# A change to a kernel

A Trainium2 kernel in raw Bass. Each change is traced through the code before it is run; then its result is given, and at the end why.

## The inputs

The reference program's inputs, by name, type and shape:

~~~text
x: float32 [32, 64, 256]
cond_64: float32 [32, 64]
mask_BxS_bf1: bool [32, 64]
L0_cond_g_norm: float32 [256]
L0_cond_Wq: float32 [256, 1024]
L0_cond_Wkv: float32 [256, 128]
L0_cond_q_scale: float32 [64]
L0_cond_k_scale: float32 [64]
L0_cond_null_attn_bias: float32 [16]
L0_cond_w0: float32 [1, 256]
L0_cond_b0: float32 [256]
L0_cond_g0: float32 [256]
L0_cond_w1: float32 [256, 256]
L0_cond_b1: float32 [256]
L0_cond_g1: float32 [256]
L0_cond_w2: float32 [256, 16]
L0_cond_b2: float32 [16]
L0_cond_Wout: float32 [1024, 256]
L0_cond_g_out: float32 [256]
L0_attn_Wq: float32 [256, 256]
L0_attn_Wk: float32 [256, 256]
L0_attn_Wv: float32 [256, 256]
L0_attn_Wo: float32 [256, 256]
L0_attn_decay_logit: float32 []
L0_attn_out_scale: float32 []
L0_cond2_wt: float32 [8, 256]
L0_cond2_wg: float32 [8, 64]
L0_cond2_w_gate: float32 [8, 256, 128]
L0_cond2_w_up: float32 [8, 256, 128]
L0_cond2_w_down: float32 [8, 128, 256]
L0_cond2_sw_gate: float32 [256, 256]
L0_cond2_sw_up: float32 [256, 256]
L0_cond2_sw_down: float32 [256, 256]
L0_ffn_W1: float32 [256, 1024]
L0_ffn_b1: float32 [1024]
L0_ffn_W2: float32 [1024, 256]
L0_ffn_b2: float32 [256]
~~~

## The kernel

This version passes the check below. Parts that the changes do not touch are left out, as marked.

~~~python
import concourse.bass as bass
from concourse import mybir
from contextlib import ExitStack
F32 = mybir.dt.float32
F32R = mybir.dt.float32r
U32 = mybir.dt.uint32
I32 = mybir.dt.int32
U8 = mybir.dt.uint8
ALU = mybir.AluOpType
ACT = mybir.ActivationFunctionType
AX_X = mybir.AxisListType.X
P = 128
B, S, D = (32, 64, 256)
T = B * S
NT = T // P
KD = D // P
H, DH = (16, 64)
HP = H // 2
NK = S + 1
QKV = H * DH + 2 * DH
NB3 = 3
QB = QKV // NB3
QH = QB // DH
PB = QH // 2
E, M = (8, 128)
# ... lines 26 to 31 left out
TG = GT // P
SB = GT // S
BATCHES = ((0, 8), (8, 8))
# ... lines 35 to 44 left out
BANK = 512
LATE = FB + E + B + KD * E
def adaln_attention_ffn(nc, a, out):
    ctx = ExitStack()
    with ctx:
        def sb(name, shape, dt=F32, scope=ctx):
            return scope.enter_context(nc.sbuf_tensor(name, shape, dt))
        xs = sb('xs', [P, NT, D])
        ident = sb('ident', [P, P])
# ... lines 54 to 87 left out
        with ExitStack() as first:
            def s1(name, shape, dt=F32):
                return sb(name, shape, dt, first)
# ... lines 91 to 93 left out
            wout_h = s1('wout_h', [P, HP, D], F32R)
            wout_l = s1('wout_l', [P, HP, D], F32R)
# ... lines 96 to 100 left out
            bias = s1('bias', [P, H, NK])
            biasm = s1('biasm', [P, H, NK])
            mneg = s1('mneg', [P, NT, NK])
            decay = s1('decay', [P, P])
            colsc = s1('colsc', [P, 32])
            half = s1('half', [P, H + 1])
# ... lines 107 to 112 left out
            xn = s1('xn', [P, D])
            xnT_h = s1('xnT_h', [P, KD, P], F32R)
            xnT_l = s1('xnT_l', [P, KD, P], F32R)
            sq = s1('sq', [P, H + 1, DH])
            ss = s1('ss', [P, H + 1])
            sc = s1('sc', [P, H + 1])
            rn = s1('rn', [P, H + 1])
# ... lines 120 to 127 stand in the diff
            mx = s1('mx', [P, H])
            pe = s1('pe', [P, H, NK])
            den = s1('den', [P, H])
            rden = s1('rden', [P, H])
            pr = s1('pr', [P, H * S])
# ... lines 133 to 139 left out
            with ExitStack() as early2:
# ... lines 141 to 146 left out
                w2p = s2('w2p', [P, KD, H])
                relT = s2('relT', [H, 2 * DH])
                goutr = s2('goutr', [P, D])
                nulls = s2('nulls', [P, 2 * DH + H])
                nkB, nullb, nvr = nulls[:, 0:DH], nulls[:, DH:DH + H], nulls[0:2, DH + H:2 * DH + H]
                nksq = s2('nksq', [P, DH])
                mask_u = s2('mask_u', [P, NT, S], U8)
                zeros = s2('zeros', [P, 2, 2, P])
            pT_h = s1('pT_h', [P, HP, P], F32R)
            pT_l = s1('pT_l', [P, HP, P], F32R)
            oT_h = s1('oT_h', [P, HP, P], F32R)
            oT_l = s1('oT_l', [P, HP, P], F32R)
# ... lines 159 to 180 left out
        with ExitStack() as routing:
            lg = sb('lg', [P, NT, E], scope=routing)
            score = sb('score', [P, NT, E], scope=routing)
# ... lines 184 to 215 left out
        bank = [ctx.enter_context(nc.psum_tensor(f'bank{i}', [P, BANK], F32)) for i in range(8)]
        xdram = nc.dram_tensor('slot_x', (ROWS, D), F32, kind='Internal')
        ydram = nc.dram_tensor('slot_y', (SLOTS * P, D), F32, kind='Internal')
        rel_dram = nc.dram_tensor('rel_scratch', (H, S, S), F32, kind='Internal')
        sems = {}
        for n in '''ld_x0 ld_x1 ld_x2 ld_rows ld_qkv ld_q2 ld_out ld_att ld_mlp ld_cols ld_mask ld_late st_rel ld_bias ld_u ld_f st_out
                    pc vc p_const p_tables p_ln    v_zero v_null  v_ln v_hn
                    v_rawqkv v_lower v_fold   v_decay  v_lin
# ... lines 224 to 230 stand in the diff
                    ohs rank_t pos tab st_zero st_x ld_xq0 ld_xq1 ld_xq2 ld_xq3 st_y0 st_y1 ld_g0 ld_g1 ld_g2 ld_g3
                    bx_t bxh bxl bgu_t bg ba bh bht_t bhh bhl bdn_t by
                    gate_t up_t gs lk hw hh hl down_t p ym yv yT_t yT_h yT_l f1_t fr fh fl f2_t obuf'''.split():
            sems[n] = ctx.enter_context(nc.semaphore('s_' + n))
        counted = {}
        def upto(name):
            counted[name] = counted.get(name, 0) + 1
            return counted[name]
        def due(count):
            return max(count, 0) if isinstance(count, int) else count
        def settle(e):
            e.memset(carrier[:, :], 0.0)
        GN, GO, KSC, QSC, DLG, OSC, NKC, NVC, G0, G1, B2C, NSS, NRN, KQS, LNV, LNR, GOS, NKK, NX, MXN, ABX, EXA, LNA, LND, EX1 = (0, 2, 4, 5, 6, 7, 8, 9, 10, 12, 14, 15, 16, 17, 18, 19, 20, 22, 23, 24, 25, 26, 27, 28, 29)
# ... lines 244 to 250 stand in the diff
        SPLIT0 = 0
        def at_step(mapping, i):
            if isinstance(i, int) and i in mapping:
                mapping[i]()
        def pipeline(e, body, after={}):
            def edge(i):
                body(i, i % 2, lambda off: 0 <= i + off < NT, divmod(i - SPLIT0, 2) if i >= SPLIT0 else None)
                at_step(after, i)
# ... lines 259 to 265 left out
        def batch_of(g):
            return [b for b, (t0, n) in enumerate(BATCHES) if t0 <= g * TG < t0 + n][0]
        def batch_bank(b):
            return bank[1 if b % 2 == 0 else 0]
        def x_parts(g, k):
            h, l = (x1A_h, x1A_l) if g < 2 else (x1B_h, x1B_l)
            at_g = slice(g % 2 * GT, (g % 2 + 1) * GT)
# ... lines 273 to 281 left out
        def split_passes(e, dst, stat, mov, start, stop, **kw):
            e.matmul(dst, stat[0], mov[0], start=start, stop=False, **kw)
            e.matmul(dst, stat[0], mov[1], start=False, stop=False, **kw)
# ... lines 285 to 292 left out
        def _(e):
# ... lines 294 to 299 left out
            e.dma_start(colsc[:, 0:B2C + 1], a['cols']).then_inc(sems['ld_cols'], 16)
            e.dma_start(nulls[:, :], a['nulls'].to_broadcast([P, 2 * DH + H])).then_inc(sems['ld_cols'], 16)
            e.dma_start(raw_qkv[:, :, H * DH:QKV], kp('c_Wkv')).then_inc(sems['ld_qkv'], 16)
            e.dma_start(raw_qkv[:, :, 2 * QB:H * DH], kp('c_Wq')[:, :, 2 * QB:H * DH]).then_inc(sems['ld_qkv'], 16)
            e.dma_start(raw_qkv[:, :, 0:2 * QB], kp('c_Wq')[:, :, 0:2 * QB]).then_inc(sems['ld_q2'], 16)
# ... lines 305 to 315 left out
            for b in range(2):
                e.dma_start(bias[b * S:(b + 1) * S, :, 0:S], rel_dram.ap().rearrange('h i j -> i h j')).then_inc(sems['ld_bias'], 16)
# ... lines 318 to 335 left out
            with e.Fori(0, ZPARTS) as x:
                e.wait_ge(sems['unit'], due(x + NS))
                load_unit(gate_e, up_e, down_e, bass.ds(x, 1))
                e.dma_start(zero_v[bass.ds(x, 1), :, :, :].rearrange('c p q d -> p (c q) d'), zrow[:, :].rearrange('p (o d) -> p o d', o=1).to_broadcast([P, ROWS // P // ZPARTS, D])).then_inc(sems['st_zero'], 16)
# ... lines 340 to 374 left out
        def _(e):
            def diagonal(t, pattern, base, cm):
                return e.affine_select(out=t, in_=t, compare_op=ALU.not_equal, fill=1.0, base=base, pattern=pattern, channel_multiplier=cm)
            e.memset(half[:, :], -0.5).then_inc(sems['pc'], 1)
            e.wait_ge(sems['pc'], upto('pc'))
            e.memset(posrow[:, :], 1.0).then_inc(sems['pc'], 1)
            e.wait_ge(sems['pc'], upto('pc'))
            e.iota(posrow[0:1, 0:DH], pattern=[[-1, DH]], base=S - 1, channel_multiplier=0, allow_small_or_imprecise_dtypes=True).then_inc(sems['pc'], 1)
            e.wait_ge(sems['pc'], upto('pc'))
            e.memset(ident[:, :], 0.0).then_inc(sems['pc'], 1)
            e.wait_ge(sems['pc'], upto('pc'))
            diagonal(ident[:, :], [[-1, P]], 0, 1).then_inc(sems['pc'], 1)
            e.wait_ge(sems['pc'], upto('pc'))
            def position_norm(n):
                e.wait_ge(sems['v_ln'], due(n + 1))
                e.tensor_tensor(col(LNR, DH), col(LNV, DH), half[0:DH, 0:1], ALU.pow).then_inc(sems['p_ln'], 1)
                e.wait_ge(sems['p_ln'], upto('p_ln'))
            def constants():
                e.memset(zeros[:, :, :, :], 0.0).then_inc(sems['pc'], 1)
                e.wait_ge(sems['pc'], upto('pc'))
                before = mneg[:, 0:2, 0:S]
                e.memset(before, 1.0).then_inc(sems['pc'], 1)
                e.wait_ge(sems['pc'], upto('pc'))
                e.tensor_copy(ones[:, :].rearrange('p (a b) -> p a b', b=S), before).then_inc(sems['pc'], 1)
                e.wait_ge(sems['pc'], upto('pc'))
                e.affine_select(out=before, in_=before, compare_op=ALU.is_gt, fill=0.0, base=0, pattern=[[S, 2], [1, S]], channel_multiplier=-1).then_inc(sems['pc'], 1)
# ... lines 401 to 408 stand in the diff
                e.wait_ge(sems['pc'], upto('pc'))
            def late_constants():
                e.wait_ge(sems['ld_mask'], 16 * 1)
                e.tensor_scalar(mneg[:, :, 0:S], mask_u[:, :, :], -1.0, BIG, ALU.add, ALU.mult).then_inc(sems['pc'], 1)
                e.wait_ge(sems['pc'], upto('pc'))
                e.memset(zrow[:, :], 0.0).then_inc(sems['pc'], 1)
                e.wait_ge(sems['pc'], upto('pc'))
                e.memset(cg[:, :, :, :], 0.0).then_inc(sems['pc'], 1)
                e.wait_ge(sems['pc'], upto('pc'))
                e.memset(pair_of[:, :], 0.0).then_inc(sems['pc'], 1)
                e.wait_ge(sems['pc'], upto('pc'))
                diagonal(pair_of[:, :].rearrange('p (a b) -> p a b', b=S), [[-1, 2], [0, S]], 0, 1).then_inc(sems['pc'], 1)
                e.wait_ge(sems['pc'], upto('pc'))
                e.iota(iota_j[:, :], pattern=[[1, SLOTS]], base=0, channel_multiplier=0, allow_small_or_imprecise_dtypes=True).then_inc(sems['pc'], 1)
                e.wait_ge(sems['pc'], upto('pc'))
                for n in range(WORD):
                    e.memset(powers[:, :].rearrange('p (w n) -> p w n', n=WORD)[:, :, n:n + 1], float(E ** n)).then_inc(sems['pc'], 1)
                    e.wait_ge(sems['pc'], upto('pc'))
                for b in range(NB):
                    e.memset(rmask[b][:, :, :], 1.0).then_inc(sems['pc'], 1)
                    e.wait_ge(sems['pc'], upto('pc'))
                    e.memset(rmask[b][:, :, 0:1], 0.0).then_inc(sems['pc'], 1)
                    e.wait_ge(sems['pc'], upto('pc'))
                e.iota(decay[:, :], pattern=[[-1, P]], base=-1, channel_multiplier=1, allow_small_or_imprecise_dtypes=True).then_inc(sems['pc'], 1)
                e.wait_ge(sems['pc'], upto('pc'))
                e.iota(iota_e[:, :], pattern=[[1, E]], base=0, channel_multiplier=0, allow_small_or_imprecise_dtypes=True).then_inc(sems['p_const'], 1)
                e.wait_ge(sems['p_const'], upto('p_const'))
            def after_norm0():
                constants()
                position_norm(1)
                e.wait_ge(sems['v_null'], 1)
                e.tensor_tensor(col(NRN), col(NSS), half[:, 0:1], ALU.pow).then_inc(sems['p_tables'], 1)
# ... lines 441 to 453 stand in the diff
            def first_bias():
                e.wait_ge(sems['ld_bias'], 16 * 2)
                mask_bias(0)
            after_keys = {0: first_bias}
            def after_first_scores():
# ... lines 459 to 461 left out
                e.wait_ge(sems['v_rawqkv'], due(NB3))
            def mask_decay():
                e.wait_ge(sems['a_decay'], 3)
                e.affine_select(out=decay[:, :], in_=decay[:, :], compare_op=ALU.is_gt, fill=0.0, base=0, pattern=[[-1, P]], channel_multiplier=1).then_inc(sems['pc'], 1)
                e.wait_ge(sems['pc'], upto('pc'))
                e.memset(decay[S:P, 0:S], 0.0).then_inc(sems['p_tables'], 1)
                e.wait_ge(sems['p_tables'], upto('p_tables'))
            def after_second_scores():
                e.wait_ge(sems['v_lower'], 1)
            def mask_bias(i):
                e.wait_ge(sems['sim'], due(NB3 * i))
                e.tensor_tensor(biasm[:, :, :], bias[:, :, :], (mneg[:, i:i + 1, :] if isinstance(i, int) else mneg[:, bass.ds(i, 1), :]).to_broadcast([P, H, NK]), ALU.add).then_inc(sems['biasm'], 1)
            def split_unit(u):
                e.wait_ge(sems['unit_h'], due(u + 1))
                e.tensor_tensor(at_tile(wu_l, u), stage[:, :], at_tile(wu_h, u).bitcast(F32), ALU.subtract).then_inc(sems['unit'], 1)
# ... lines 477 to 494 stand in the diff
                    e.wait_ge(sems['pT_t'], due(2 * (i - 1)))
                    e.tensor_tensor(pr[:, :].rearrange('p (h k) -> p h k', h=H), pe[:, :, 0:S], rden[:, :].rearrange('p (h o) -> p h o', o=1).to_broadcast([P, H, S]), ALU.mult).then_inc(sems['pr'], 1)
# ... lines 497 to 502 left out
                if live(0):
                    e.wait_ge(sems['mx'], due(i + 1))
                    e.tensor_tensor(sim[:, :, :], sim[:, :, :], mx[:, :].rearrange('p (h o) -> p h o', o=1).to_broadcast([P, H, NK]), ALU.subtract).then_inc(sems['simc'], 1)
# ... lines 506 to 512 stand in the diff
                    e.wait_ge(sems['xn'], due(i + 2))
                    e.tensor_tensor(rs1[:, :], ve1[:, :], half[:, 0:1], ALU.pow).then_inc(sems['ln1_rs'], 1)
# ... lines 515 to 518 left out
            for b, (t0, n) in enumerate(BATCHES):
# ... lines 520 to 539 left out
        def _(e):
# ... lines 541 to 550 left out
            def qkv_upper(c):
                for k in range(KD):
                    last = e.activation(wqkv_h[:, k, c * QB:(c + 1) * QB], raw_qkv[:, k, c * QB:(c + 1) * QB], ACT.Copy, scale=col(GN + k))
# ... lines 554 to 562 left out
            def wout_upper():
                e.wait_ge(sems['ld_out'], 16 * 1)
                e.activation(wout_h[:, :, :], raw_out[:, :, :], ACT.Copy).then_inc(sems['a_wouth'], 1)
                e.wait_ge(sems['a_wouth'], upto('a_wouth'))
            def wvo_upper():
                e.wait_ge(sems['v_fold'], 2 + KD)
                e.activation(wvo_h[:, :, :], wvo_f[:, :, :], ACT.Copy).then_inc(sems['a_tables'], 1)
                e.wait_ge(sems['a_tables'], upto('a_tables'))
            before_squares = {-1: before_first_squares, 0: wvo_upper, NT: lambda: x_upper(1)}
            def decay_exp():
                e.wait_ge(sems['v_decay'], 1)
                e.activation(col(EXA), col(ABX), ACT.Exp, scale=-1.0).then_inc(sems['a_decay'], 1)
                e.wait_ge(sems['a_decay'], upto('a_decay'))
            def decay_log():
                e.wait_ge(sems['v_decay'], 2)
                e.activation(col(LNA), col(EX1), ACT.Ln).then_inc(sems['a_decay'], 1)
                e.wait_ge(sems['a_decay'], upto('a_decay'))
            def decay_power():
                e.wait_ge(sems['v_decay'], 3)
                e.activation(decay[:, :], decay[:, :], ACT.Exp, scale=col(LND)).then_inc(sems['a_decay'], 1)
                e.wait_ge(sems['a_decay'], upto('a_decay'))
            def wt_upper():
                e.wait_ge(sems['ld_late'], 16 * 2)
                e.activation(wt_h[:, :, :], wt_raw[:, :, :], ACT.Copy).then_inc(sems['a_tables'], 1)
# ... lines 587 to 593 stand in the diff
                if live(1):
                    e.wait_ge(sems['xnT'], due(i + 2))
                    e.wait_ge(sems['qkv'], due(NB3 * (i + 1)))
                    e.activation(xnT_h[:, :, :], bank[0][:, 0:D].rearrange('p (k t) -> p k t', k=KD), ACT.Copy).then_inc(sems['xnT_h'], 1)
                if live(-3):
                    e.wait_ge(sems['rt_t'], due(i - 2))
                    e.wait_ge(sems['vo_t'], due(i - 3))
                    e.activation(rT_h[:, :, :], bank[7][:, 0:D].rearrange('p (k t) -> p k t', k=KD), ACT.Copy).then_inc(sems['rT_h'], 1)
                if live(-1):
                    e.wait_ge(sems['av_t'], due(2 * (i - 1)))
                    for c in range(2):
                        e.wait_ge(sems['pT_t'], due(2 * (i - 1) + c + 1))
                        e.activation(pT_h[:, 4 * c:4 * c + 4, :], bank[4 + c][:, :].rearrange('p (b t) -> p b t', b=4), ACT.Copy).then_inc(sems['pT_h'], 1)
                def z_copy():
                    e.wait_ge(sems['znT_t'], due(i - 1))
                    e.wait_ge(sems['sc_t'], due(i - 2))
# ... lines 610 to 616 stand in the diff
                        e.activation(sq[:, QH * c:QH * c + n, :], bank[1 + c][:, 0:n * DH].rearrange('p (h d) -> p h d', d=DH), ACT.Square).then_inc(sems['sq'], 1)
                        if m == 1 and live(-2):
                            z_copy()
                elif live(-2):
                    z_copy()
                if live(-1):
                    e.wait_ge(sems['wo_t'], due(i - 1))
                    for b in range(2):
                        e.wait_ge(sems['av_t'], due(2 * (i - 1) + b + 1))
                        e.activation(oT_h[:, :, b * S:(b + 1) * S], bank[6 + b][:, :].rearrange('p (c t) -> p c t', c=HP), ACT.Identity, bias=col(NVC)).then_inc(sems['oT_h'], 1)
                if live(0):
                    e.wait_ge(sems['simc'], due(i + 1))
                    e.wait_ge(sems['pr'], due(i))
                    e.activation(pe[:, :, :], sim[:, :, :], ACT.Exp).then_inc(sems['pe'], 1)
                if live(1):
                    e.wait_ge(sems['av_t'], due(2 * i))
                    e.wait_ge(sems['qkv'], due(NB3 * (i + 2)))
# ... lines 634 to 639 stand in the diff
                if part is not None and part[1] == 0:
                    u = part[0]
                    e.wait_ge(sems['ld_u'], 48 * (u + 1))
                    e.activation(at_tile(wu_h, u), stage[:, :], ACT.Copy).then_inc(sems['unit_h'], 1)
            def split_dense(c):
                e.wait_ge(sems['ld_f'], 16 * (2 if c < KD else 4))
                dst = w1_h[:, c, :] if c < KD else w2_h[:, (c - KD) * 4:(c - KD) * 4 + 4, :].rearrange('p k n -> p (k n)')
                e.activation(dst, fstage[:, c % 2, :], ACT.Copy).then_inc(sems['f_h'], 1)
            def x_upper(g):
                for k in range(KD):
                    e.wait_ge(sems['x1T_t'], due(KD * g + k + 1))
                    e.activation(x_parts(g, k)[0], bank[2 + k][:, :], ACT.Copy).then_inc(sems['x1T_h'], 1)
            def router_exp(b):
                t0, n = BATCHES[b]
                e.wait_ge(sems['lgs'], due(b + 1))
                e.activation(le[:, t0:t0 + n, :], lg[:, t0:t0 + n, :], ACT.Exp, scale=0.5).then_inc(sems['ra'], 1)
            def first_x():
                e.wait_ge(sems['lg_t'], 1)
                e.activation(cg[:, :, 0, :], bank[1][0:2, 0:NT * E].rearrange('p (t e) -> p t e', e=E), ACT.Copy).then_inc(sems['cg'], 1)
# ... lines 659 to 661 left out
            def unit_gate(n):
                e.wait_ge(sems['gate_t'], due(n + 1))
                e.wait_ge(sems['lk'], due(n))
                e.activation(gs[:, :], gate_bank(n)[:, :], ACT.Copy, scale=0.01).then_inc(sems['gs'], 1)
            def unit_upper(n):
# ... lines 667 to 669 left out
                e.activation(hh[:, n % 2, :], hw[:, n % 2, :], ACT.Copy).then_inc(sems['hh'], 1)
            def shared_out(g):
                e.wait_ge(sems['down_t'], due(NS * (g + 1)))
                for c in range(2):
                    e.activation(p_all[:, g * TG + 2 * c:g * TG + 2 * c + 2, :], bank[2 + c][:, :].rearrange('p (t n) -> p t n', t=2), ACT.Copy).then_inc(sems['p'], 1)
# ... lines 675 to 691 left out
            def slot_x(s):
                e.wait_ge(sems['bx_t'], due(s + 1))
                e.wait_ge(sems['bgu_t'], due(s - 1))
                e.activation(bxT_h[:, s % 2, :, :, :].rearrange('p t k m -> p (t k m)'), bank[s % 2][:, :], ACT.Copy).then_inc(sems['bxh'], 1)
            def slot_leak(s):
                e.wait_ge(sems['bgu_t'], due(s + 1))
                e.wait_ge(sems['ba'], due(s))
                e.activation(bg[:, :, :], bank[2 + s % 2][:, :].rearrange('p (t h m) -> p t h m', t=2, h=2)[:, :, 0, :], ACT.Copy, scale=0.01).then_inc(sems['bg'], 1)
            def slot_h(s):
                e.wait_ge(sems['bht_t'], due(s + 1))
                e.wait_ge(sems['bdn_t'], due(s - 1))
                e.activation(bhT_h[:, s % 2, :, :], bank[4 + s % 2][:, 0:2 * P].rearrange('p (t m) -> p t m', t=2), ACT.Copy).then_inc(sems['bhh'], 1)
            def slot_y(s):
                e.wait_ge(sems['bdn_t'], due(s + 1))
                e.wait_ge(sems[f'st_y{s % 2}'], 16 * (s // 2))
                e.activation(yb[:, s % 2, :, :], bank[6 + s % 2][:, :].rearrange('p (t n) -> p t n', t=2), ACT.Copy).then_inc(sems['by'], 1)
            e.activation(b2hl[:, :], b2r[:, :], ACT.Copy).then_inc(sems['b2_h'], 1)
# ... lines 709 to 726 left out
            def y_upper(g):
                for k in range(KD):
                    e.wait_ge(sems['yT_t'], due(KD * g + k + 1))
                    e.wait_ge(sems['f1_t'], due(FB * g))
                    e.activation(yT_h[:, k, :], bank[k][:, :], ACT.Copy).then_inc(sems['yT_h'], 1)
# ... lines 732 to 746 left out
        def _(e):
            e.wait_ge(sems['pc'], 5)
# ... lines 749 to 768 left out
            def after_first_stats():
                e.wait_ge(sems['ld_cols'], 16 * 2)
                e.tensor_scalar(col(KQS), col(KSC), col(QSC), 8.0, ALU.mult, ALU.mult).then_inc(sems['vc'], 1)
                e.wait_ge(sems['vc'], upto('vc'))
                e.tensor_scalar(col(NX), col(DLG), -1.0, None, ALU.mult).then_inc(sems['vc'], 1)
                e.wait_ge(sems['vc'], upto('vc'))
                e.tensor_tensor(col(ABX), col(NX), col(DLG), ALU.max).then_inc(sems['v_decay'], 1)
                e.wait_ge(sems['v_decay'], upto('v_decay'))
                position_scale(0)
            def after_first_xn():
# ... lines 779 to 782 left out
                e.tensor_scalar(nvhl[:, :], nvhl[:, :].bitcast(F32), ident[0:2, 0:1], None, ALU.mult).then_inc(sems['vc'], 1)
                e.wait_ge(sems['vc'], upto('vc'))
                e.scalar_tensor_tensor(nvhl[:, :], nvf[:, :], ident[0:2, 1:2], nvhl[:, :].bitcast(F32), ALU.mult, ALU.add).then_inc(sems['vc'], 1)
# ... lines 786 to 788 left out
                e.reduce_sum(col(NSS), nksq[:, :], AX_X).then_inc(sems['vc'], 1)
                e.wait_ge(sems['vc'], upto('vc'))
                e.tensor_scalar(col(NSS), col(NSS), 1e-24, None, ALU.max).then_inc(sems['v_null'], 1)
                e.wait_ge(sems['v_null'], upto('v_null'))
                e.wait_ge(sems['pc'], 6)
# ... lines 794 to 803 left out
            def bias_table():
                e.wait_ge(sems['t_mlp'], 3)
                e.tensor_scalar(relT[:, 0:DH], bank[7][0:H, 0:DH], col(B2C, H), None, ALU.add).then_inc(sems['v_lin'], 1)
                e.wait_ge(sems['v_lin'], upto('v_lin'))
                e.wait_ge(sems['p_tables'], 1)
                e.tensor_scalar(col(NKK), col(NKC), col(NRN), col(KQS), ALU.mult, ALU.mult).then_inc(sems['v_null'], 1)
                e.wait_ge(sems['v_null'], upto('v_null'))
            before_second_sums = {-1: bias_table}
            def fold_qk():
# ... lines 813 to 816 left out
                for k in range(KD):
                    e.scalar_tensor_tensor(mqk[:, k, :], bank[7][:, k * D:(k + 1) * D], col(GO + k), goutr[:, :], ALU.mult, ALU.mult).then_inc(sems['v_fold'], 1)
                    e.wait_ge(sems['v_fold'], upto('v_fold'))
            def decay_rate():
# ... lines 821 to 823 left out
                e.tensor_scalar(col(MXN), col(NX), 0.0, None, ALU.max).then_inc(sems['vc'], 1)
                e.wait_ge(sems['vc'], upto('vc'))
                e.wait_ge(sems['a_decay'], 2)
                e.tensor_tensor(col(LND), col(LNA), col(MXN), ALU.add).then_inc(sems['vc'], 1)
                e.wait_ge(sems['vc'], upto('vc'))
                e.tensor_scalar(col(LND), col(LND), -1.0, None, ALU.mult).then_inc(sems['v_decay'], 1)
# ... lines 830 to 834 left out
            def decay_sum():
                e.wait_ge(sems['a_decay'], 1)
                e.tensor_scalar(col(EX1), col(EXA), 1.0, None, ALU.add).then_inc(sems['v_decay'], 1)
                e.wait_ge(sems['v_decay'], upto('v_decay'))
            def decay_ready():
                e.wait_ge(sems['p_tables'], 3)
            before_retrieval = {0: lambda: [fold_vo(), wout_lower()], 3: decay_ready}
            def fold_vo():
                for k in range(KD):
                    e.tensor_tensor(col(GOS + k), col(GO + k), col(OSC), ALU.mult).then_inc(sems['vc'], 1)
                    e.wait_ge(sems['vc'], upto('vc'))
                e.wait_ge(sems['t_fold'], 3)
                e.tensor_scalar(wvo_f[:, 0, :], bank[6][:, 0:D], col(GOS), None, ALU.mult).then_inc(sems['vc'], 1)
                e.wait_ge(sems['vc'], upto('vc'))
                e.tensor_scalar(wvo_f[:, 1, :], bank[6][:, D:2 * D], col(GOS + 1), None, ALU.mult).then_inc(sems['v_fold'], 1)
# ... lines 850 to 861 left out
            def layer_norm_stats(src, n, t, m, ve_ready, ve, rs_taken):
# ... lines 863 to 865 left out
                e.bn_aggr(mv[:, n, :], st6[:, n, :]).then_inc(sems[m], 1)
                e.wait_ge(sems[m], due(2 * t + 2))
# ... lines 868 to 877 stand in the diff
                    e.tensor_scalar(xn[:, :], at_tile(xs, i + 1), mv[:, 0, 0:1], rs1[:, 0:1], ALU.subtract, ALU.mult).then_inc(sems['xn'], 1)
                at_step(after_xn, i)
                if live(0):
                    e.wait_ge(sems['v_h'], due(i + 1))
                    for b, r in ((0, 0), (0, 1), (1, 0), (1, 1)):
                        at_b = (slice(r * DH, (r + 1) * DH), par, b, slice(r * DH, (r + 1) * DH))
                        last = e.tensor_tensor(vblk_l[at_b], bank[NB3][b * S:(b + 1) * S, QB - DH:QB], vblk_h[at_b].bitcast(F32), ALU.subtract)
                    last.then_inc(sems['vblk'], 1)
# ... lines 886 to 891 left out
                at_step(before_retrieval, i)
                if live(-3):
                    e.wait_ge(sems['sc_t'], due(i - 2))
                    e.wait_ge(sems['rt_t'], due(i - 3))
                    e.scalar_tensor_tensor(at[:, :], bank[7][:, 0:P], D ** (-0.5), decay[:, :], ALU.mult, ALU.mult).then_inc(sems['at'], 1)
# ... lines 897 to 906 stand in the diff
                    e.tensor_scalar(zn[:, par, :], bank[6][:, 0:D], mv[:, 1, 0:1], rs2[:, 0:1], ALU.subtract, ALU.mult).then_inc(sems['zn'], 1)
                if live(0):
                    e.wait_ge(sems['sim'], due(NB3 * (i + 1)))
                    e.reduce_max(mx[:, :], sim[:, :, :], AX_X).then_inc(sems['mx'], 1)
                at_step(before_lower, i)
# ... lines 912 to 914 left out
                if live(-1):
                    for c in range(2):
                        e.wait_ge(sems['pT_h'], due(2 * (i - 1) + c + 1))
# ... lines 918 to 927 stand in the diff
                    sums(0)
                if live(2):
                    if isinstance(i, int):
                        e.wait_ge(sems['ld_x0' if i + 2 < 2 else 'ld_x1' if i + 2 < 4 else 'ld_x2'], 16 * 1)
                    e.wait_ge(sems['xn'], due(i + 2))
                    layer_norm_stats(at_tile(xs, i + 2), 0, i + 2, 'mv1', 'ln1_ve', ve1, 'ln1_rs')
# ... lines 934 to 939 stand in the diff
                        e.scalar_tensor_tensor(oT_l[:, :, b * S:(b + 1) * S], bank[6 + b][:, :].rearrange('p (c t) -> p c t', c=HP), col(NVC), oT_h[:, :, b * S:(b + 1) * S].bitcast(F32), ALU.add, ALU.subtract).then_inc(sems['oT_l'], 1)
                if live(0):
                    e.wait_ge(sems['pe'], due(i + 1))
                    e.reduce_sum(den[:, :], pe[:, :, :], AX_X).then_inc(sems['den'], 1)
                    e.wait_ge(sems['den'], due(i + 1))
                    e.wait_ge(sems['pr'], due(i))
                    e.reciprocal(rden[:, :], den[:, :]).then_inc(sems['rden'], 1)
                if live(-3):
                    e.wait_ge(sems['vo_t'], due(i - 2))
# ... lines 949 to 963 stand in the diff
                pick = lambda w1, w2: w1[:, c, :] if c < KD else w2[:, (c - KD) * 4:(c - KD) * 4 + 4, :].rearrange('p k n -> p (k n)')
                e.tensor_tensor(pick(w1_l, w2_l), fstage[:, c % 2, :], pick(w1_h, w2_h).bitcast(F32), ALU.subtract).then_inc(sems['f_l'], 1)
# ... lines 966 to 972 left out
            def over_experts(t, n):
                return t.rearrange('p (t o) -> p t o', o=1).to_broadcast([P, n, E])
            def rlink(ins):
                ins.then_inc(sems['vc'], 1)
                e.wait_ge(sems['vc'], upto('vc'))
            def router_logits(b):
                t0, n = BATCHES[b]
                ts = slice(t0, t0 + n)
# ... lines 981 to 984 left out
            def router_top(b):
                t0, n = BATCHES[b]
                ts = slice(t0, t0 + n)
# ... lines 988 to 990 left out
                rlink(e.tensor_tensor(score[:, ts, :], le[:, ts, :], over_experts(lrec[:, ts], n), ALU.mult))
                settle(e)
                for t in range(t0, t0 + n):
                    last = e.max(top[:, t, :], score[:, t, :])
# ... lines 995 to 1005 left out
                e.tensor_tensor_scan(cs[b][:, :, :].rearrange(flat), rmask[b][:, :, :].rearrange(flat), ohs[b][:, :, :].bitcast(F32).rearrange(flat), 0.0, ALU.mult, ALU.add).then_inc(sems['ohs'], 1)
# ... lines 1007 to 1135 left out
            for g in range(G):
# ... lines 1137 to 1145 left out
                for c in range(2):
                    i = g * TG + 2 * c
                    e.wait_ge(sems['f2_c'], due(2 * g + c + 1))
                    e.tensor_tensor(p_all[:, i:i + 2, :], bank[6 + c][:, :].rearrange('p (t n) -> p t n', t=2), xs[:, i:i + 2, :], ALU.add).then_inc(sems['obuf'], 1)
        @block.tensor
        def _(e):
            e.wait_ge(sems['pc'], 5)
# ... lines 1153 to 1173 left out
            after_xnT = {-1: first_hidden}
            def first_banks(m):
                if m == 0:
                    e.wait_ge(sems['pc'], 8)
# ... lines 1178 to 1183 left out
            def after_first_projection():
# ... lines 1185 to 1199 left out
                e.wait_ge(sems['p_tables'], 2)
# ... lines 1201 to 1204 left out
            def body(i, par, live, part):
                if live(-2):
                    e.wait_ge(sems['oT_h'], due(2 * (i - 1)))
                    e.wait_ge(sems['oT_l'], due(2 * (i - 1) - 1))
                    for c in range(HP):
                        upper_passes(e, bank[6][:, 0:D], (wout_h[:, c, :], wout_l[:, c, :]), oT_h[:, c, :], c == 0)
                    e.wait_ge(sems['oT_l'], due(2 * (i - 1)))
                    for c in range(HP):
                        last = e.matmul(bank[6][:, 0:D], oT_l[:, c, :], wout_h[:, c, :], start=False, stop=c == HP - 1)
                    last.then_inc(sems['wo_t'], 1)
                if live(0):
                    e.wait_ge(sems['kn2'], due(i + 1))
                    e.wait_ge(sems['znT'], due(i - 2))
                    e.transpose(bank[0][:, 0:P], kn2[:, :, :].rearrange('p a d -> p (a d)'), ident[:, :]).then_inc(sems['kT_t'], 1)
                    e.wait_ge(sems['x1'], due(i - 3))
                    e.wait_ge(sems['uT'], due(i - 2))
                    for c in (1, 0):
                        e.wait_ge(sems['qn'], due(NB3 * i + (NB3, 2)[c]))
                        for j in range(4):
                            h = 8 * c + 2 * j
                            last = e.transpose(bank[4 + c][:, j * P:(j + 1) * P], qn[:, h:h + 2, :].rearrange('p h d -> p (h d)'), ident[:, :])
# ... lines 1226 to 1232 stand in the diff
                at_step(after_xnT, i)
                if live(-3):
                    e.wait_ge(sems['uT'], due(i - 2))
                    e.wait_ge(sems['oT_l'], due(2 * (i - 1) if live(-2) else 2 * NT))
                    for k in range(KD):
# ... lines 1238 to 1252 stand in the diff
                        last = e.matmul(bank[7][:, k * P:(k + 1) * P], zn[:, 1 - par, k * P:(k + 1) * P], at[:, :], start=True, stop=True)
                    last.then_inc(sems['rt_t'], 1)
                at_step(while_retrieving, i)
                if live(-1):
                    e.wait_ge(sems['pr'], due(i))
                    e.wait_ge(sems['qT'], due(2 * (i + 1) if live(0) else 2 * NT))
                    e.wait_ge(sems['xnT_l'], due(i + 2 if live(1) else NT))
                    for c in range(2):
                        for j in range(4):
                            h = 8 * c + 2 * j
                            last = e.transpose(bank[4 + c][:, j * P:(j + 1) * P], pr[:, h * S:(h + 2) * S], ident[:, :])
                        last.then_inc(sems['pT_t'], 1)
                def z_transpose():
                    e.wait_ge(sems['zn'], due(i - 1))
                    e.wait_ge(sems['xnT_l'], due(i + 2 if live(1) else NT))
                    for k in range(KD):
                        last = e.transpose(bank[0][:, k * P:(k + 1) * P], zn[:, par, k * P:(k + 1) * P], ident[:, :])
                    last.then_inc(sems['znT_t'], 1)
                if live(1):
                    e.wait_ge(sems['xnT_l'], due(i + 2))
                    for m, c in enumerate(BANKS3):
                        e.wait_ge(sems['sim'], due(NB3 * i + m + 1))
                        at_step(before_bank[m], i)
                        for k in range(KD):
                            last = split_passes(e, bank[1 + c][:, 0:QB], (xnT_h[:, k, :], xnT_l[:, k, :]), (wqkv_h[:, k, c * QB:(c + 1) * QB], wqkv_l[:, k, c * QB:(c + 1) * QB]), k == 0, k == KD - 1)
                        if c == NB3 - 1:
                            last = e.matmul(bank[NB3][:, QB - DH:QB], ones[0:2, :], nvhl[:, :], start=False, stop=True, skip_group_check=True)
# ... lines 1280 to 1282 left out
                at_step(before_values, i)
                if live(-2) and (not live(1)):
                    z_transpose()
                if live(-1):
                    e.wait_ge(sems['pT_l'], due(2 * i))
                    e.wait_ge(sems['vblk'], due(i))
# ... lines 1289 to 1312 left out
            def logits(g):
# ... lines 1314 to 1316 left out
                lo = (g * TG - BATCHES[b][0]) * 2 * E
                e.matmul(batch_bank(b)[:, lo:lo + TG * 2 * E], pair_of[:, :], cg[:, g * TG:(g + 1) * TG, :, :], start=True, stop=False, skip_group_check=True)
                for t in range(TG):
                    dst = batch_bank(b)[:, lo + t * 2 * E:lo + (t + 1) * 2 * E]
# ... lines 1321 to 1325 left out
            def ranks(b):
                n = BATCHES[b][1]
                e.wait_ge(sems['ohs'], due(b + 1))
                dst = batch_bank(b)[:, BANK // 2:BANK // 2 + n * E].rearrange('p (e t) -> p e t', t=n)
# ... lines 1330 to 1332 left out
                e.matmul(dst, ones[:, :], cs[b][:, :, 0:n], start=False, stop=True, skip_group_check=True).then_inc(sems['rank_t'], 1)
# ... lines 1334 to 1348 left out
            def down(n):
# ... lines 1350 to 1353 left out
                for t in range(TG):
                    dst = bank[2 + t // 2][:, t % 2 * D:(t % 2 + 1) * D]
# ... lines 1356 to 1360 left out
                e.wait_ge(sems['sim'], due(NB3 * NT))
# ... lines 1362 to 1413 left out
            def slot_gate_up(s):
                e.wait_ge(sems['bxl'], due(s + 1))
                e.wait_ge(sems['bh'], due(s - 1))
                for t in range(2):
                    u = slot_unit(2 * s + t)
                    dst = bank[2 + s % 2][:, t * D:(t + 1) * D]
# ... lines 1420 to 1458 left out
            def y_transpose(g):
                e.wait_ge(sems['yT_l'], due(KD * g))
                for t in range(TG):
                    e.wait_ge(sems['yv'], due(TG * g + t + 1))
                    for k in range(KD):
                        ins = e.transpose(bank[k][:, t * P:(t + 1) * P], yg[:, g % 2, 0, t, k * P:(k + 1) * P], ident[:, :])
# ... lines 1465 to 1543 left out
~~~

## The check

Each version is built for the chip and then run in the instruction-level simulator with its race detector on. The run must end, and the outputs must be finite and agree with the reference within bounds. A version can fail by a data race, a semaphore race, a deadlock, NaN or inf, wrong values, a read of memory that it has not written, or a refusal by the build. The simulator fills memory that was never written with NaN and refuses most reads of bytes that still belong to an earlier tile. The race detector takes semaphore waits and drains, with what follows from them, as order. Queue order serves between TensorE's matmuls and transposes, except in the row-tile case below; on another engine it does not order a compute instruction's write after an earlier compute instruction's read, whatever the distance. It also counts as data races, when nothing orders them, two engines on one PSUM bank and 32-partition quadrant, reads included; two matmuls from different row tiles of one tiling mode into one bank and quadrant; and two Pool instructions in which different Q7 cores both read or both write the same 16 partitions, the cores being counted from each operand's start partition. A wait on an engine's compute instruction covers its earlier compute instructions. Most reads of SBUF or PSUM bytes last written under another tensor's name are refused, padding included.

## Change 1, to the kernel above

~~~diff
--- before.py
+++ after.py
@@ -120,8 +120,7 @@
             qn = s1('qn', [P, H, DH])
             kn2 = s1('kn2', [P, 2, DH])
             qT = s1('qT', [P, HP, P])
-            kT = s1('kT', [P, P])
-            kblk = s1('kblk', [P, 2, 2 * NK])
+            kh = s1('kh', [P, 2, NK])
             vblk_h = s1('vblk_h', [P, 2, 2, P], F32R)
             vblk_l = s1('vblk_l', [P, 2, 2, P], F32R)
             sim = s1('sim', [P, H, NK])
@@ -224,7 +223,7 @@
                     a_sil a_qkvh a_wouth  a_decay   a_tables
                     t_hT t_mlp t_fold    unit_h unit
                     mv1 ln1_ve ln1_rs xn xnT xnT_h xnT_l qkv sq ss ss_c rn qn kn2 v_h
-                    kT_t kT kblk vblk qT_t qT sim_t biasm sim mx simc pe den rden pr
+                    kT_t kh vblk qT_t qT sim_t biasm sim mx simc pe den rden pr
                     pT_t pT_h pT_l av_t oT_h oT_l wo_t mv2 ln2_ve ln2_rs zn
                     znT_t znT uT_t uT sc_t at rt_t rT_h rT_l vo_t x1
                     f_h f_l b2_h b2_hl x1T_t x1T_h x1T_l f2_c cg lg_t lgs ra
@@ -244,7 +243,15 @@
         def col(c, n=P):
             return colsc[0:n, c:c + 1]
         BANKS3 = tuple(reversed(range(NB3)))
-        NORM_PARTS = ((2 * QH, H + 1), (0, 2 * QH))
+        NORM_PARTS = ((2 * QH, H + 1), (QH, 2 * QH), (0, QH))
+        LAST_PAIR = HP - 1
+        def score_place(r, c):
+            return (bank[3], r * NK) if c == LAST_PAIR else (bank[2 - r], c * NK)
+        def score_part(t, m):
+            return t[:, 2 * LAST_PAIR:H, :] if m == 0 else t[:, m - 1:2 * LAST_PAIR:2, :]
+        def score_bank(m):
+            n = (2, LAST_PAIR, LAST_PAIR)[m]
+            return bank[3 - m][:, 0:n * NK].rearrange('p (h k) -> p h k', k=NK)
         FIRST_I, LAST_I = (-2, NT + 2)
         STEADY0, STEADY1 = (4, NT - 3)
         PAIRS = (STEADY1 - STEADY0 + 1) // 2
@@ -401,8 +408,6 @@
                 e.wait_ge(sems['pc'], upto('pc'))
                 e.tensor_copy(strict[:, :].rearrange('p (a b) -> p a b', b=S), before).then_inc(sems['pc'], 1)
                 e.wait_ge(sems['pc'], upto('pc'))
-                e.memset(kblk[:, :, :], 0.0).then_inc(sems['pc'], 1)
-                e.wait_ge(sems['pc'], upto('pc'))
                 e.memset(relT[:, :], -BIG).then_inc(sems['pc'], 1)
                 e.wait_ge(sems['pc'], upto('pc'))
                 e.memset(mneg[:, :, S:NK], 0.0).then_inc(sems['pc'], 1)
@@ -441,13 +446,10 @@
                 e.wait_ge(sems['p_tables'], upto('p_tables'))
                 late_constants()
             def after_first_projection():
-                e.wait_ge(sems['rn'], 2)
+                e.wait_ge(sems['rn'], NB3)
                 e.wait_ge(sems['ln1_rs'], 2)
                 e.wait_ge(sems['v_null'], 2)
-                for r in range(2):
-                    for b in range(2):
-                        last = e.tensor_copy(kblk[r * DH:(r + 1) * DH, b, r * NK + S:r * NK + S + 1], colsc[r * DH:(r + 1) * DH, NKK:NKK + 1])
-                last.then_inc(sems['p_tables'], 1)
+                e.tensor_copy(kh[:, :, S], colsc[:, NKK:NKK + 1].to_broadcast([P, 2])).then_inc(sems['p_tables'], 1)
                 e.wait_ge(sems['p_tables'], upto('p_tables'))
                 e.tensor_copy(bias[:, :, S:NK], nullb.rearrange('p (h o) -> p h o', o=1)).then_inc(sems['pc'], 1)
                 e.wait_ge(sems['pc'], upto('pc'))
@@ -477,18 +479,11 @@
             position_norm(0)
             def body(i, par, live, part):
                 if live(0):
-                    e.wait_ge(sems['kT'], due(i + 1))
-                    e.wait_ge(sems['sim_t'], due(NB3 * i))
-                    e.wait_ge(sems['rn'], due(2 * (i + 1)))
+                    e.wait_ge(sems['rn'], due(NB3 * (i + 1)))
                     e.wait_ge(sems['ln1_rs'], due(i + 2 if live(1) else NT))
                     if not (isinstance(i, int) and i == 0):
                         e.wait_ge(sems['biasm'], due(i + 1))
                     e.wait_ge(sems['pr'], due(i - 1))
-                    for r in range(2):
-                        head = slice(r * DH, (r + 1) * DH)
-                        last = e.tensor_tensor(kblk[head, :, r * NK:r * NK + S], kT[head, :].rearrange('p (b s) -> p b s', b=2), colsc[head, KQS:KQS + 1].rearrange('p (o s) -> p o s', o=1).to_broadcast([DH, 2, S]), ALU.mult)
-                    last.then_inc(sems['kblk'], 1)
-                    e.wait_ge(sems['kblk'], due(i + 1))
                 at_step(after_keys, i)
                 if live(-1):
                     e.wait_ge(sems['rden'], due(i))
@@ -506,7 +501,7 @@
                 if live(1):
                     e.wait_ge(sems['qn'], due(NB3 * (i + 1)))
                     for n, (lo, hi) in enumerate(NORM_PARTS):
-                        e.wait_ge(sems['ss_c'], due(2 * (i + 1) + n + 1))
+                        e.wait_ge(sems['ss_c'], due(NB3 * (i + 1) + n + 1))
                         e.tensor_tensor(rn[:, lo:hi], sc[:, lo:hi], half[:, lo:hi], ALU.pow).then_inc(sems['rn'], 1)
                 if live(2):
                     e.wait_ge(sems['ln1_ve'], due(i + 3))
@@ -587,7 +582,8 @@
                 e.wait_ge(sems['a_tables'], upto('a_tables'))
             def body(i, par, live, part):
                 if live(0):
-                    e.wait_ge(sems['sim_t'], due(NB3 * i))
+                    e.wait_ge(sems['kT_t'], due(i + 1))
+                    e.activation(kh[:, :, 0:S], bank[0][:, 0:P].rearrange('p (b s) -> p b s', b=2), ACT.Copy, scale=col(KQS)).then_inc(sems['kh'], 1)
                     for n, c in enumerate((1, 0)):
                         e.wait_ge(sems['qT_t'], due(2 * i + n + 1))
                         e.activation(qT[:, 4 * c:4 * c + 4, :], bank[4 + c][:, :].rearrange('p (b t) -> p b t', b=4), ACT.Copy).then_inc(sems['qT'], 1)
@@ -610,7 +606,7 @@
                     e.activation(znT[:, :, :], bank[0][:, 0:D].rearrange('p (k t) -> p k t', k=KD), ACT.Copy).then_inc(sems['znT'], 1)
                 at_step(before_squares, i)
                 if live(1):
-                    e.wait_ge(sems['ss'], due(2 * (i + 1)))
+                    e.wait_ge(sems['ss'], due(NB3 * (i + 1)))
                     for m, c in enumerate(BANKS3):
                         e.wait_ge(sems['qkv'], due(NB3 * (i + 1) + m + 1))
                         n = min(QH, H + 1 - QH * c)
@@ -634,6 +630,9 @@
                     for b, r in ((0, 0), (0, 1), (1, 0), (1, 1)):
                         last = e.activation(vblk_h[r * DH:(r + 1) * DH, 1 - par, b, r * DH:(r + 1) * DH], bank[NB3][b * S:(b + 1) * S, QB - DH:QB], ACT.Copy)
                     last.then_inc(sems['v_h'], 1)
+                    e.wait_ge(sems['rn'], due(NB3 * (i + 1) + 1))
+                    e.wait_ge(sems['kT_t'], due(i + 1))
+                    e.activation(kn2[:, :, :], bank[NB3][:, QB - 2 * DH:QB - DH].rearrange('p (o d) -> p o d', o=1).to_broadcast([P, 2, DH]), ACT.Copy, scale=rn[:, H:H + 1]).then_inc(sems['kn2'], 1)
                 if live(-2):
                     e.wait_ge(sems['uT_t'], due(i - 1))
                     e.activation(uT[:, :, :], bank[5][:, 0:D].rearrange('p (k t) -> p k t', k=KD), ACT.Copy).then_inc(sems['uT'], 1)
@@ -868,10 +867,6 @@
                 e.wait_ge(sems[rs_taken], due(t))
                 e.tensor_scalar(ve[:, :], mv[:, n, 1:2], EPS, None, ALU.add).then_inc(sems[ve_ready], 1)
             def body(i, par, live, part):
-                if live(0):
-                    e.wait_ge(sems['kT_t'], due(i + 1))
-                    e.wait_ge(sems['kblk'], due(i))
-                    e.tensor_copy(kT[:, :], bank[0][:, 0:P]).then_inc(sems['kT'], 1)
                 if live(1):
                     e.wait_ge(sems['ln1_rs'], due(i + 2))
                     e.wait_ge(sems['xnT'], due(i + 1))
@@ -897,10 +892,9 @@
                 if live(0):
                     e.wait_ge(sems['biasm'], due(i + 1))
                     e.wait_ge(sems['pe'], due(i))
-                    for m, c in enumerate(BANKS3):
-                        n = min(QH, H - QH * c)
+                    for m in range(NB3):
                         e.wait_ge(sems['sim_t'], due(NB3 * i + m + 1))
-                        e.tensor_tensor(sim[:, QH * c:QH * c + n, :], bank[1 + c][:, 0:n * NK].rearrange('p (h k) -> p h k', k=NK), biasm[:, QH * c:QH * c + n, :], ALU.add).then_inc(sems['sim'], 1)
+                        e.tensor_tensor(score_part(sim, m), score_bank(m), score_part(biasm, m), ALU.add).then_inc(sems['sim'], 1)
                 if live(-2):
                     e.wait_ge(sems['ln2_rs'], due(i - 1))
                     e.wait_ge(sems['rt_t'], due(i - 3))
@@ -918,10 +912,10 @@
                         e.tensor_tensor(pT_l[:, 4 * c:4 * c + 4, :], bank[4 + c][:, :].rearrange('p (b t) -> p b t', b=4), pT_h[:, 4 * c:4 * c + 4, :].bitcast(F32), ALU.subtract).then_inc(sems['pT_l'], 1)
                 def sums(n):
                     lo, hi = NORM_PARTS[n]
-                    e.wait_ge(sems['sq'], due(NB3 * (i + 1) + (1, NB3)[n]))
+                    e.wait_ge(sems['sq'], due(NB3 * (i + 1) + n + 1))
                     e.reduce_sum(ss[:, lo:hi], sq[:, lo:hi, :], AX_X).then_inc(sems['ss'], 1)
-                    e.wait_ge(sems['ss'], due(2 * (i + 1) + n + 1))
-                    e.wait_ge(sems['rn'], due(2 * (i + 1)))
+                    e.wait_ge(sems['ss'], due(NB3 * (i + 1) + n + 1))
+                    e.wait_ge(sems['rn'], due(NB3 * (i + 1)))
                     e.tensor_scalar(sc[:, lo:hi], ss[:, lo:hi], 1e-24, None, ALU.max).then_inc(sems['ss_c'], 1)
                 at_step(before_sums, i)
                 if live(1):
@@ -934,6 +928,7 @@
                 at_step(before_second_sums, i)
                 if live(1):
                     sums(1)
+                    sums(2)
                 if live(-1):
                     for b in range(2):
                         e.wait_ge(sems['oT_h'], due(2 * (i - 1) + b + 1))
@@ -949,15 +944,11 @@
                     e.tensor_tensor(at_tile(xs, i - 3), bank[4][:, 0:D], at_tile(xs, i - 3), ALU.add).then_inc(sems['x1'], 1)
                 at_step(before_norms, i)
                 if live(1):
-                    e.wait_ge(sems['rn'], due(2 * (i + 1) + 1))
-                    e.wait_ge(sems['kT_t'], due(i + 1))
-                    e.wait_ge(sems['v_h'], due(i + 2))
-                    e.tensor_scalar(kn2[:, :, :], bank[NB3][:, QB - 2 * DH:QB - DH].rearrange('p (o d) -> p o d', o=1).to_broadcast([P, 2, DH]), rn[:, H:H + 1], None, ALU.mult).then_inc(sems['kn2'], 1)
+                    e.wait_ge(sems['kn2'], due(i + 2))
                     e.wait_ge(sems['qT_t'], due(2 * (i + 1)))
-                    for c in BANKS3:
+                    for m, c in enumerate(BANKS3):
                         n = min(QH, H - QH * c)
-                        if c < NB3 - 1:
-                            e.wait_ge(sems['rn'], due(2 * (i + 2)))
+                        e.wait_ge(sems['rn'], due(NB3 * (i + 1) + m + 1))
                         e.tensor_tensor(qn[:, QH * c:QH * c + n, :], bank[1 + c][:, 0:n * DH].rearrange('p (h d) -> p h d', d=DH), rn[:, QH * c:QH * c + n].rearrange('p (h o) -> p h o', o=1).to_broadcast([P, n, DH]), ALU.mult).then_inc(sems['qn'], 1)
             def split_dense(c):
                 e.wait_ge(sems['f_h'], due(c + 1))
@@ -1226,7 +1217,7 @@
                         last.then_inc(sems['qT_t'], 1)
                 if live(1):
                     e.wait_ge(sems['xn'], due(i + 2))
-                    e.wait_ge(sems['kT'], due(i + 1))
+                    e.wait_ge(sems['kh'], due(i + 1))
                     for k in range(KD):
                         last = e.transpose(bank[0][:, k * P:(k + 1) * P], xn[:, k * P:(k + 1) * P], ident[:, :])
                     last.then_inc(sems['xnT'], 1)
@@ -1238,15 +1229,28 @@
                         last = e.matmul(bank[7][:, 0:P], znT[:, k, :], uT[:, k, :], start=k == 0, stop=k == KD - 1)
                     last.then_inc(sems['sc_t'], 1)
                 if live(0):
-                    e.wait_ge(sems['kblk'], due(i + 1))
+                    e.wait_ge(sems['kh'], due(i + 1))
                     e.wait_ge(sems['vblk'], due(i + 1))
-                    for c in reversed(range(HP)):
-                        if c % 4 == 3:
-                            e.wait_ge(sems['qT'], due(2 * i + (1 if c > 4 else 2)))
+                    def score(r, c):
+                        dst, lo = score_place(r, c)
+                        head = slice(r * DH, (r + 1) * DH)
                         for b in range(2):
-                            last = e.matmul(bank[1 + c // PB][b * S:(b + 1) * S, c % PB * 2 * NK:(c % PB + 1) * 2 * NK], qT[:, c, b * S:(b + 1) * S], kblk[:, b, :], start=True, stop=True)
-                        if c % PB == 0:
-                            last.then_inc(sems['sim_t'], 1)
+                            last = e.matmul(dst[b * S:(b + 1) * S, lo:lo + NK], qT[head, c, b * S:(b + 1) * S], kh[head, b, :], start=True, stop=True)
+                        return last
+                    e.wait_ge(sems['qT'], due(2 * i + 1))
+                    e.wait_ge(sems['p_tables'], 2)
+                    score(0, LAST_PAIR)
+                    score(1, LAST_PAIR - 1)
+                    score(0, LAST_PAIR - 1)
+                    score(1, LAST_PAIR).then_inc(sems['sim_t'], 1)
+                    for c in reversed(range(LAST_PAIR - 1)):
+                        if c == 3:
+                            e.wait_ge(sems['qT'], due(2 * i + 2))
+                            e.wait_ge(sems['p_tables'], 2)
+                        for r in range(2):
+                            last = score(r, c)
+                            if c == 0:
+                                last.then_inc(sems['sim_t'], 1)
                 if live(-3):
                     e.wait_ge(sems['at'], due(i - 2))
                     for k in range(KD):
~~~

### Trace

1. The hunks in order:
 - Buffers: `kT` [P,P] and `kblk` [P,2,2*NK] go, and `kh` [P,2,NK] comes.
 - Semaphores: `kT` and `kblk` are replaced by `kh`.
 - `NORM_PARTS` has three parts. `score_place`, `score_part` and `score_bank` map heads to banks 1, 2 and 3.
 - Pool: the `kblk` memset goes. The null key goes to `kh[:, :, S]`. The `kblk` build goes, and `rn` counts by NB3.
 - ScalarE: writes `kh` from bank 0 with scale KQS. `ss` counts by NB3. ScalarE now writes `kn2` from bank 3.
 - VectorE: the `kT` copy goes. The score evacuation is regrouped, there are three `sums`, and `qn` waits on `kn2` and on `rn` per part.
 - TensorE: `xnT` waits on `kh`. The scores become 64-row matmuls through `score`.

2. Does removing a `pc` increment shift a waited count? The Pool order gives half 1, posrow 2, iota 3, ident 4, diagonal 5, zeros 6, before 7 and ones 8. The removed memset came after `strict`, so the printed waits at 5, 6 and 8 keep their meaning.

3. Are all bytes of `kh` written before the first score? Columns 0:64 are written by ScalarE with `sems['kh']`, and TensorE waits `due(i + 1)`. Column 64 is written by Pool with `p_tables`, and TensorE waits `p_tables` at 2 before `score(0, LAST_PAIR)`. No zero block is needed, because `kh[head, b, :]` takes only its own 64 rows.

4. May ScalarE overwrite `kh` while scores of trip i-1 still read it? The old `sim_t` wait is gone. The new one is `e.wait_ge(sems['kT_t'], due(i + 1))`. That transpose is issued in trip i, after the scores of trip i-1, and the check says a wait covers the engine's earlier instructions. The `qT` rewrite is behind the same wait.

5. Is bank 0 free for reuse? `xnT` waits `kh` at i+1. On trip NT-1, where `live(1)` is false, the scores wait `kh` earlier on the same queue than `z_transpose`. Both uses follow the ScalarE read.

6. The norm counts. Parts are (12,17), (6,12), (0,6), against squares made in bank order 3, 2, 1 with 5, 6 and 6 heads. On i = -1 the waits are `sq` 1, 2, 3, `ss` 1, 2, 3 and `ss_c` 1, 2, 3, and `rn` ends at 3. On i = 0 they run 4 to 6. On the last `live(1)` trip, i = NT-2 = 14, `ss` ends at 48. These agree with ScalarE's `ss` wait of `NB3 * (i + 1)`.

7. Does ScalarE's new wait on `rn` close a cycle? On i = -1 `kn2` waits `rn` at 1, from Pool after `ss_c` 1, from VectorE after `sq` 1, which ScalarE issued earlier in the same trip. On a middle trip `pe` also precedes `kn2`, and its `simc` comes before Pool's `rn`. VectorE reaches `sums(0)` before `den`. `kT_t` at i+1 belongs to trip i of TensorE, ahead of the projections ScalarE has already waited for. The printed lines hold no cycle. `before_sums` is partly left out.

8. Who else touches `kn2`, `rn[:, H]` and bank 3? VectorE waits `kn2` at i+2 before reading bank 3 for `qn`, so the two engines do not read that bank together there. Pool rewrites `rn` only after `qn`, which follows `kn2`. KQS reaches ScalarE by the chain VectorE, `ss_c`, Pool, `rn`, ScalarE, `kn2`, TensorE, `kT_t`.

9. Does the evacuation match the placement? NK is 65. Bank 3 has heads 14 and 15 at columns 0 and 65. Bank 2 has r = 0, c = 0..6 and bank 1 has r = 1, each 7*65 = 455 columns, under 512. `score_part` picks 14:16, then 0:14:2, then 1:14:2, from banks 3, 2, 1. `sim_t` rises on `score(1, 7)`, then on `score(0, 0)` (bank 2), then on `score(1, 0)` (bank 1). The values are right, and `qkv` refills banks 3, 2, 1 against `sim` in the same order.

10. Which row tiles meet in one bank? `head = slice(r * DH, (r + 1) * DH)` puts r = 0 on rows 0..63 and r = 1 on rows 64..127: two row tiles of one 64-row mode. For c = 0..6 each row tile has its own bank: r = 0 bank 2, r = 1 bank 1. For c = 7 `score_place` returns `(bank[3], r * NK)` for both. So `score(0, LAST_PAIR)` with b = 0 writes bank 3, partitions 0..63, columns 0..64 from row tile 0, and `score(1, LAST_PAIR)` with b = 0 writes bank 3, the same partitions, columns 65..129 from row tile 64. With b = 1 the same happens on partitions 64..127.

11. Does something order those two writes? Between them stand `score(1, 6)` into bank 1 and `score(0, 6)` into bank 2, four matmuls and no wait. The `qT` and `p_tables` waits stand before the first. `sim_t` rises only on the last, and TensorE does not wait on it. The spacing suggests an intent to let row tile 0 drain: `score(0, 6)` reuses row tile 0 before `score(1, 7)` starts. The Trainium skill's PSUM page says different row tiles cannot access one bank at the same time and that software must synchronise them, with an error at four or more columns. Its TensorE page says matmuls start and complete in order, yet with overlapping spans between tiles. The check excludes row tiles from queue order, so the two intervening scores are spacing rather than a stated order.

12. Do the old full-array writes add to this? The projections use another tiling mode, and the scores follow waits on `qn` and `vblk`, so banks 1 to 3 have been read out. Only the pair in step 11 stays open.

13. Weighing. Values, counts and space hold on the printed lines, and no deadlock shows. The open place is bank 3, written from two row tiles with only issue order between, on every trip from i = 0. A data race there is the expected first failure. The remaining doubt is whether the interleaving by `score(0, 6)` counts as order.

Verdict before the run: it fails with a data race (chance of passing: 36 in 100).

### Result

The version failed with a data race.

~~~text
PsumBankConflict: PSUM bank conflict (core 0): PE WRITE(bank3) and the earlier PE WRITE(bank3) both use PSUM bank 3, partitions 0-31, and nothing orders them: the earlier instruction is PE instruction #55 and engine PE is only synchronized with PE instructions through #48. PSUM collision: two Tensor Engine matmuls from different row tiles (stationary operands at SBUF partitions 0 and 64, tiling mode 64x64) write the same PSUM bank quadrant (partitions 0-63 and 0-63) without ordering. The PE array runs different row tiles of one tiling mode concurrently; on trn2 this is NRT error 1004 (PSUM_COLLISION) at 4 or more fp32 columns per matmul and silently wrong sums at 1-2 columns.
Prior Instruction I-3999 :  PE Matmult wait:S[s_p_tables]>=2 out=[dt.float32@bank3_set:[[512, 64], [1, 65]]] in=[dt.float32@kh_set:[[130, 64], [1, 65]], dt.float32@qT_set+896:[[1024, 64], [1, 64]]] start_tensor_calc=True stop_tensor_calc=True tile_size=(64, 64) tile_position=(0, 0) 
Current Instruction I-4005 :  PE Matmult out=[dt.float32@bank3_set+65:[[512, 64], [1, 65]]] in=[dt.float32@kh_set+8320:[[130, 64], [1, 65]], dt.float32@qT_set+66432:[[1024, 64], [1, 64]]] start_tensor_calc=True stop_tensor_calc=True tile_size=(64, 64) tile_position=(64, 0) 
~~~

## Trying a fix

Steps 10 and 11 found this: I-3999 is `score(0, LAST_PAIR)`, I-4005 `score(1, LAST_PAIR)`, at SBUF partitions 0 and 64 in bank3; PE is synchronized only through #48, short of #55. The repair needs a completion wait between them; seven 65-column blocks fill banks 1 and 2.

~~~diff
--- before.py
+++ after.py
@@ -224,5 +224,5 @@
                     t_hT t_mlp t_fold    unit_h unit
                     mv1 ln1_ve ln1_rs xn xnT xnT_h xnT_l qkv sq ss ss_c rn qn kn2 v_h
-                    kT_t kh vblk qT_t qT sim_t biasm sim mx simc pe den rden pr
+                    kT_t kh vblk qT_t qT sim_a sim_t biasm sim mx simc pe den rden pr
                     pT_t pT_h pT_l av_t oT_h oT_l wo_t mv2 ln2_ve ln2_rs zn
                     znT_t znT uT_t uT sc_t at rt_t rT_h rT_l vo_t x1
@@ -1240,7 +1240,8 @@
                     e.wait_ge(sems['qT'], due(2 * i + 1))
                     e.wait_ge(sems['p_tables'], 2)
-                    score(0, LAST_PAIR)
+                    score(0, LAST_PAIR).then_inc(sems['sim_a'], 1)
                     score(1, LAST_PAIR - 1)
                     score(0, LAST_PAIR - 1)
+                    e.wait_ge(sems['sim_a'], due(i + 1))
                     score(1, LAST_PAIR).then_inc(sems['sim_t'], 1)
                     for c in reversed(range(LAST_PAIR - 1)):
~~~

`sim_a` rises once per trip, on the second matmul of `score(0, LAST_PAIR)`, and the wait for i + 1 covers both halves before row tile 64 enters bank 3. The signal stands earlier in the same queue, so no cycle arises. The semaphore total returns to that of the passing kernel. The remaining risk is a second fault in later trips or in left-out lines, hidden by the first; the printed waits around `kn2` and `kh` appear sound. Chance of passing: 85 in 100.

The patched version passed the check.

The run confirms that a completion wait between the two bank 3 scores is enough for the check, and no second fault appeared; the patched version was not run on a chip. The patch cures the fault and keeps the 64-row scores. A wait is not the only order of things that the check would accept: a different bank for `score(1, LAST_PAIR)` would also part the two row tiles, but the printed lines do not show a free one. It gives up any overlap of `score(1, LAST_PAIR)`, and of the scores queued after it, with an unfinished `score(0, LAST_PAIR)`. The printed scores show no other bank shared by two row tiles.

## Why change 1 failed

The deciding rule is in the check and the Trainium skill's PSUM page: queue order does not protect different row tiles of one tiling mode in one bank and quadrant, so software has to order them.

Before the change each score matmul took all 128 rows against the zero-padded `kblk`, so no second row tile existed.

The hazard is real on a chip: 65 columns exceed the four at which the PSUM page reports error 1004. Whether these spaced matmuls actually overlap there was not run.

The trace in hindsight. Step 11 decided it, after step 10 set the two row tiles on bank 3.

Step 13 says the bank 3 fault stands "on every trip from i = 0". That is false: the scores sit under `live(0)`, so they run on trips 0 to 15, while `LAST_I` is 18.

The recounted numbers of steps 6 and 9 hold: `ss` ends at 48, and 7*65 is 455.

The failing run settles the doubt left in step 13: the intervening `score(0, 6)` does not count as order. Step 7 rested partly on the left-out `before_sums` and step 8 on the unprinted placement of the KQS hook. The patched version, which leaves both as they were, ran to the end without a deadlock or a race.

To carry over. When matmuls use different row tiles of one tiling mode, list for each PSUM bank and quadrant which row tiles write it. Two different ones need separate banks or quadrants, or an order that rests on the completion of the first, such as a semaphore wait; intervening matmuls do not give that order.
